# A change to a kernel

A Trainium2 kernel in raw Bass. Each change is traced through the code before it is run; then its result is given, and at the end why.

## The inputs

From the reference program:

~~~python
kernel_name = 'mk_conv_preact_d4_conv_nhwc128_r2_b13b2c'
~~~

The reference program's inputs, by name, type and shape:

~~~text
x: float32 [4, 128, 128, 64]
L0_conv_kernel: float32 [3, 3, 64, 64]
L0_conv_bias: float32 [64]
L0_conv_W: float32 [64, 64]
L1_conv_off_w: float32 [2, 3, 3, 32, 18]
L1_conv_off_b: float32 [2, 18]
L1_conv_dw_w: float32 [2, 3, 3, 1, 288]
L1_conv_dw_b: float32 [2, 288]
L1_conv_pw_w: float32 [2, 1, 1, 288, 32]
L1_conv_pw_b: float32 [2, 32]
L2_conv_Wf: float32 [64, 132]
L2_conv_bf: float32 [132]
L2_conv_k0: float32 [3, 3, 1, 64]
L2_conv_k1: float32 [5, 5, 1, 64]
L2_conv_k2: float32 [7, 7, 1, 64]
L2_conv_Wh: float32 [64, 64]
L2_conv_bh: float32 [64]
L2_conv_gamma: float32 [64]
L2_conv_beta: float32 [64]
L2_conv_Wp: float32 [64, 64]
L2_conv_bp: float32 [64]
L3_conv_ln1_w: float32 [64]
L3_conv_ln1_b: float32 [64]
L3_conv_Wa: float32 [64, 64]
L3_conv_Wb: float32 [64, 64]
L3_conv_Wg: float32 [64, 64]
L3_conv_ln2_w: float32 [64]
L3_conv_ln2_b: float32 [64]
L3_conv_Wf: float32 [64, 64]
~~~

## The kernel

This version passes the check below. Parts that the changes do not touch are left out, as marked.

~~~python
from collections import namedtuple
from contextlib import ExitStack
import numpy as np
import concourse.bass as bass
from concourse import mybir
F32 = mybir.dt.float32
I32 = mybir.dt.int32
U32 = mybir.dt.uint32
ALU = mybir.AluOpType
ACT = mybir.ActivationFunctionType
AX = mybir.AxisListType
ds = bass.ds
NB, H, W, C = 4, 128, 128, 64
P = 128
HP = H // 2
TILE = 4 * W
TB = HP // 4
IT = TB // 2
IMG = HP * W
PADW = W + 2
NSLOT = HP + 1
K9 = 9
G, CG = 2, 32
GK = G * K9
NOFF = GK * 2
KC = K9 * C
MCH = 5
ROWS = 4
# ... lines 29 to 31 left out
PAIR = 2 * CG
TABLE = W * H
NPAIR = G * TABLE + 1
# ... lines 35 to 37 left out
CPAD = 3
CW = W + 2 * CPAD
TOEP = 2 * H - 1
ROOM = 30400
QC = 4
EARLY = 3
MATS = ["ident", "gmean", "cmean", "ccen", "hwmean",
# ... lines 45 to 54 stand in the diff
         Stage(("table", "offsets"), 4, 2, 5))
BEHIND = (Stage(("context_norm", "context_fold"), 1, 1, NORM), Stage(("context",), 2, 4, 3), Stage(("depthwise",), 8, 1, 10),
          Stage(("modulate",), 4, 2, 9), Stage(("operands_norm", "operands_fold"), 1, 1, NORM), Stage(("operands",), 4, 2, 10),
          Stage(("triangle",), 2, 4, 6), Stage(("close",), 4, 2, 11))
STEP = 14
LAST = NB - 1
def shares(b):
    if b == 0:
        plan, alone = [(s, 0) for s in OFFSETS] + [(s, a) for a in range(1, NB) for s in AHEAD], 2
    else:
        plan, alone = [(s, b - 1) for s in BEHIND], 3
# ... lines 66 to 70 left out
def weave(*flows):
    times = [next(f, None) for f in flows]
    while any(t is not None for t in times):
        k = min((t, k) for k, t in enumerate(times) if t is not None)[1]
        times[k] = next(flows[k], None)
def timed(flow, start, span):
    for phase in flow:
# ... lines 78 to 84 stand in the diff
    def leave(stage, b):
        for f in stage.flows:
            if stage.end:
                finish.get(f, lambda b, parts: None)(b, stage.first + stage.steps * stage.parts)
    def alone(stages, b):
        for stage in stages:
            enter(stage, b)
# ... lines 92 to 98 stand in the diff
            elif flows:
                if stage.flows[0] != "depthwise":
                    count = count * 2 // flight(b)
                with eng.Fori(0, count) as i:
                    weave(*(f(b, i) for f in flows))
            leave(stage, b)
# ... lines 105 to 110 stand in the diff
        done = 1
        if b:
            with eng.Fori(1, 2) as i:
                weave(step(n + i, b, i))
            done = 2
        for stage, at in shares(b):
# ... lines 117 to 129 left out
def build(nc, x, mats, vecs, conv_kt, conv_w, off_w, dw_w, pw_w, dw_b, gate_w, base_loc, base_idx, taps,
          out):
    ctx = ExitStack()
    with ctx:
        def sb(name, shape, dt=F32):
            return ctx.enter_context(nc.sbuf_tensor(name, shape, dt))
        def dram(name, shape):
            return nc.dram_tensor(name, shape, F32).ap()
        def sems(*names):
            return tuple(ctx.enter_context(nc.semaphore(n)) for n in names)
        x1 = dram("x1", [P, W + NB * IMG])
        x2 = dram("x2", [P, W + NB * IMG])
        table = [dram(f"table{b}", [NPAIR * PAIR]) for b in range(NB)]
        offs = dram("offs", [NB, W, HP, 2 * NOFF])
# ... lines 144 to 151 left out
        mat = sb("mat", [P, len(MATS), P])
        M = {n: mat[:, i, :] for i, n in enumerate(MATS)}
        vec = sb("vec", [P, len(VECS)])
        V = {n: vec[:, i:i + 1] for i, n in enumerate(VECS)}
        b_off = vec[0:2 * NOFF, VECS.index("b_off"):VECS.index("b_off") + 1]
# ... lines 157 to 161 left out
        offw = sb("offw", [P, 6, 2 * NOFF])
        gw = sb("gw", [P, 8])
        zero = sb("zero", [P, W])
        stats = sb("stats", [P, TB, 6])
        gtmp = sb("gtmp", [P, 5])
        gn = sb("gn", [P, 2])
# ... lines 168 to 170 left out
        S = {"wctx": scaled[:, 0, :], "wq": scaled[:, 1, :], "ccen": scaled[:, 0, :]}
# ... lines 172 to 174 left out
        base0 = sb("base0", [P, ROWS, NOFF])
# ... lines 176 to 190 left out
        stt = [sb(f"stt{i}", [P, MCH, PADW]) for i in range(2)]
        xr = sb("xr", [P, 2, W])
        xs = sb("xs", [P, 2, W])
        dw = gat[0][:, 0, 0:MCH * K9].rearrange("p (m t) -> p m t", m=MCH)
        dwb = gat[0][:, 1, 0:MCH]
        pw = gat[0][:, 2:2 + MCH, :]
        kt = gat[1][0:C, 0:12, :]
        w0 = gat[2][0:C, 0, :]
        N_WK = MCH * 3 * 5 * C
        room = sb("room", [P, ROOM + N_WK])
        wk = room[:, ROOM:ROOM + N_WK].rearrange("p (m x c) -> p m x c", m=MCH, x=3)
        kept_g = room[:, ROOM + N_WK - IMG:ROOM + N_WK]
        at = [0]
# ... lines 204 to 214 left out
        xb = carve(IMG)
        behind_xb = at[0]
        xn = carve(NSLOT, PADW)
        ent, xa = twice(G, 8, 2, CG), twice(4, W + 1)
        oc, ot = carve(TILE), carve(8 * NOFF)
        at[0] = behind_xb
        cs, gs = (several(4, TILE) for _ in range(2))
        at[0] = behind_xb
# ... lines 223 to 226 left out
        at[0] = behind_xb
# ... lines 228 to 231 left out
        at[0] = behind_xb
        ta, tb, aT, so = (several(4, QC, W) for _ in range(4))
        PB = [ctx.enter_context(nc.psum_tensor(f"stage{i}", [P, 512], F32)) for i in range(4)]
        pt = ctx.enter_context(nc.psum_tensor("pt", [P, 4, W], F32))
        wtb = ctx.enter_context(nc.psum_tensor("wtb", [P, 512], F32))
        wt = wtb[:, 0:ROWS * GK * 4].rearrange("p (r k q) -> p r k q", r=ROWS, q=4)
# ... lines 238 to 263 stand in the diff
                dve.wait_ge(composed, 2)
                nc.vector.tensor_copy(b0, PB[2][:, 0:1])
                nc.vector.tensor_tensor(b1, PB[2][:, 6:7], V["b_pw"], ALU.add)
                nc.vector.tensor_tensor(b_p2, PB[2][:, 1:2], V["b_p"], ALU.add)
                nc.vector.tensor_copy(fused[:, 3:7], PB[2][:, 2:6])
# ... lines 269 to 274 stand in the diff
                for i in range(12):
                    mm = nc.tensor.matmul(PB[i // 8][:, (i % 8) * C:(i % 8 + 1) * C], kt[:, i, :], w0[:, 0:C],
                                          start=True, stop=True)
                mm.then_inc(composed, 1)
                nc.tensor.matmul(PB[2][:, 0:1], w0, vec[0:C, 0:1], start=True, stop=True)
                for i, (m, v) in enumerate((("wp", "beta"), ("wa", "ln1_b"), ("wb", "ln1_b"), ("wg", "ln1_b"),
                                            ("wf", "ln2_b"))):
                    nc.tensor.matmul(PB[2][:, i + 1:i + 2], M[m], V[v], start=True, stop=True)
                for m in range(MCH):
                    mm = nc.tensor.matmul(PB[2][:, 6:7], pw[:, m, :], dwb[:, m:m + 1], start=(m == 0),
# ... lines 285 to 292 stand in the diff
            "off_p", "off_b", "off_t", "off_o", "offs_out", "xa_ready", "pix", "entries")
        (right_entries,) = sems("right_entries")
        table_out = sems("table_out0", "table_out1")
        off_in, off_used, chain, idx_given, wt_given, moved, started = sems(
            "off_in", "off_used", "chain", "idx_given", "wt_given", "moved", "started")
        landed = sems(*(f"landed{r}" for r in range(ROWS)))
# ... lines 299 to 305 stand in the diff
        (gates_in,) = sems("gates_in")
        band_in = [sems(*(f"band_in{l}_{u}" for u in range(2))) for l in range(3)]
        ctx_in, mix_out, dw_p, gelu_s, mean_p, glob_s, sums, dw_chain, mixed = (
            sems(f"{n}0", f"{n}1") for n in ("ctx_in", "mix_out", "dw_p", "gelu_s", "mean_p", "glob_s",
                                             "sums", "dw_chain", "mixed"))
        q_p, q_s, m_p, xo_s, m_cen_p, m_sq_s, m_var_p, m_lg_s, m_rs_s, m_y_s, m_o_p, m_added = sems(
            "q_p", "q_s", "m_p", "xo_s", "m_cen_p", "m_sq_s", "m_var_p", "m_lg_s", "m_rs_s", "m_y_s",
            "m_o_p", "m_added")
        ca_in = sems(*(f"ca_in{u}" for u in range(4)))
        t_cen_p, t_sq_s, t_var_p, t_lg_s, t_rs_s, t_y_s, ab_p, g_p, ab_s, g_s = sems(
            "t_cen_p", "t_sq_s", "t_var_p", "t_lg_s", "t_rs_s", "t_y_s", "ab_p", "g_p", "ab_s", "g_s")
        abg_out = sems(*(f"abg_out{u}" for u in range(4)))
        a_turned, aT_s, prod, so_s = sems("a_turned", "aT_s", "prod", "so_s")
        ab_in, s_out = (sems(*(f"{n}{u}" for u in range(4))) for n in ("ab_in", "s_out"))
        c_cen_p, c_sq_s, c_var_p, c_lg_s, c_rs_s, c_y_s, c_o_p, lin_s, res_s = sems(
            "c_cen_p", "c_sq_s", "c_var_p", "c_lg_s", "c_rs_s", "c_y_s", "c_o_p", "lin_s", "res_s")
        s_in, g_in, res_out = (sems(*(f"{n}{u}" for u in range(4))) for n in ("s_in", "g_in", "res_out"))
        def pixel_bank(b, u, cx):
            return banks[2 + cx + (2 if b == 0 and u == 1 else 0)]
# ... lines 325 to 328 left out
        def meeting(eng):
            count = [0]
            def meet():
                count[0] += 1
                eng.drain().then_inc(met, 1)
                eng.wait_ge(met, 4 * count[0])
            return meet
        def xt(t, rows=slice(0, P)):
            return xb[rows, ds(t * TILE, TILE)]
        def window(slot, dx, t):
            return xn[:, ds(4 * t + slot, 4), dx:dx + W]
        def planes(d, b, t, par):
            return d[b].rearrange("c (h r) w -> r c h w", r=2)[par, :, ds(4 * t, 4), :]
        def half(a, par, n=C):
            return a[par * n:(par + 1) * n, :].rearrange("c (h w) -> c h w", w=W)
        def group(d, b, q):
            return d[b, ds(QC * q, QC), :, :].rearrange("c h w -> h c w")
# ... lines 346 to 351 stand in the diff
                            nc.gpsimd.tensor_scalar(wk[:, m, dx, (3 - dy) * C:(4 - dy) * C], pw[:, m, 0:C],
# ... lines 353 to 358 stand in the diff
                        pool.wait_ge(idx_given, v + 1)
                        pool.wait_ge(summed, v + 1)
                        pool.sem_inc(started, 1)
                        for k in range(GK):
                            nc.gpsimd.indirect_dma_start(
                                gat[r][:, k % K9 * G + k // K9, :], None, table[b].rearrange("(n e) -> n e", e=PAIR),
                                bass.IndirectOffsetOnAxis(ap=idx[:, r, k:k + 1], axis=0))\
                                .then_inc(landed[r], 16)
                for b in range(NB):
                    with pool.Fori(b * PER, (b + 1) * PER) as n:
                        step(n, b)
            @block.sync
            def _(sp):
                def load_xb(src):
                    sp.dma_start(xb, src).then_inc(xb_in, 16)
                def conv_norm(b, i):
# ... lines 375 to 381 left out
                def conv(b, i):
# ... lines 383 to 386 left out
                def conv_end(b, parts):
                    sp.wait_ge(x1_out, 16 + 16 * (IT + 1) * (b + 1))
                def table_part(b, i):
# ... lines 390 to 398 left out
                def table_end(b, parts):
                    for u in range(2):
                        sp.wait_ge(table_out[u], 16 * IT * (b + 1) + 1)
                def offsets(b, i):
# ... lines 403 to 473 left out
                def operands(b, i):
# ... lines 475 to 492 left out
                def triangle(b, i):
# ... lines 494 to 503 left out
                def close(b, i):
# ... lines 505 to 513 left out
                    for u in range(flight(b)):
                        n = b * TB + flight(b) * i + u
                        sp.wait_ge(lin_s, n + 1)
                        sp.dma_start(gt[u], g_d[:, ds(n * TILE, TILE)]).then_inc(g_in[u], 16)
# ... lines 518 to 531 stand in the diff
                        store_pairs(n - 1)
                    sp.dma_start(xr[:].rearrange("p a w -> p (a w)"), x1[:, ds(2 * n * W, 2 * W)]).then_inc(xr_in, 16)
                    if not (isinstance(n, int) and n == STEPS - 1):
# ... lines 535 to 543 left out
                        for k in range(ROWS):
                            yield 3 * k + 1
                            bands(ROWS * i + k)
# ... lines 547 to 559 stand in the diff
            def _(act):
                norms = [0]
                meet = meeting(act)
                def norm(b, i):
                    norms[0] += 1
                    yield 9
                    act.wait_ge(gn_var, norms[0])
                    nc.scalar.activation(gtmp[:, 4:5], PB[1][:, 0:1], ACT.Sqrt, bias=eps[:, 0:1])\
                        .then_inc(gn_sdev, 1)
                    yield 11
                    act.wait_ge(gn_done, norms[0])
                def normalise(t, dst):
                    src = xt(t) if len(dst.shape) == 2 else xt(t).rearrange("p (h w) -> p h w", w=W)
                    return nc.scalar.activation(dst, src, ACT.Identity, scale=gn[:, 0:1], bias=gn[:, 1:2])
                def shift(b, i):
                    yield 11
                    act.wait_ge(gn_done, norms[0])
                    act.wait_ge(padded, b + 1)
                    for q in range(4):
                        yield 11 + q
                        with act.Fori(0, TB // 4) as t:
                            nc.scalar.activation(xn[0:C, ds(4 * t + TB * q, 4), 1:W + 1],
                                                 xt(t + TB // 4 * q, slice(0, C)), ACT.Identity,
                                                 scale=gn[0:C, 0:1], bias=gn[0:C, 1:2])\
                                .then_inc(lower, 1)
                            if b:
                                nc.scalar.activation(xn[C:P, ds(4 * t + TB * q + 1, 4), 1:W + 1],
# ... lines 587 to 609 stand in the diff
                        yield 2 * u + 1
                        act.wait_ge(off_p, n + 1)
                        act.wait_ge(off_t, n + 1)
                        nc.scalar.activation(oc[0:2 * NOFF, :], PB[0][0:2 * NOFF, :], ACT.Identity, bias=b_off)\
                            .then_inc(off_b, 1)
                def context(b, i):
                    yield 2
                    for u in range(flight(b)):
                        act.wait_ge(gate_p, b * TB + flight(b) * i + u + 1 + flight(b))
                        act.wait_ge(cx_out[u], 64 * round_of(b, i, u) + 1)
                        nc.scalar.activation(gs[u][0:8, :], banks[2 * u + 1][0:8, :], ACT.Identity,
                                             bias=b_gate2[0:8, :])\
# ... lines 622 to 626 left out
                def depthwise(b, i):
                    j = b * IT + i
                    for l in range(3):
                        yield 3 + 2 * l
                        for u in range(2):
# ... lines 632 to 634 left out
                            dst = cin[l + 1][u][:, :, CPAD:CPAD + W] if l < 2 else c3[u]
# ... lines 636 to 670 left out
                def operands(b, i):
# ... lines 672 to 689 left out
                    for u in range(flight(b)):
                        act.wait_ge(g_p, n(u) + 2)
                        dst = kept_g[:, ds((flight(b) * i + u) * TILE, TILE)] if b == LAST else sg[u]
                        nc.scalar.activation(dst, banks[2 * u + 1], ACT.Sigmoid, bias=bg).then_inc(g_s, 1)
                def triangle(b, i):
# ... lines 695 to 708 left out
                def close(b, i):
# ... lines 710 to 724 left out
                    for u in range(flight(b)):
                        act.wait_ge(res_s, n(u) + 2)
                        act.dma_start(out[:, ds(n(u) * TILE, TILE)], res[u]).then_inc(res_out[u], 16)
                def step(n, b, i):
                    for r in range(ROWS):
# ... lines 730 to 733 left out
                        nc.scalar.activation(stt[r % 2][:, 0:4, 1:W + 1], pt[:], ACT.Copy).then_inc(full_ready, 1)
                        yield 3 * r + 3
                        act.wait_ge(turned, v + 3)
                        nc.scalar.activation(stt[r % 2][0:C, 4, 1:W + 1], pt[0:C, 0, :], ACT.Copy)\
                            .then_inc(st_ready, 1)
                act.sem_inc(so_s, 2)
                for a in (*gelu_s, ab_s, g_s, gate_s):
# ... lines 741 to 756 stand in the diff
                    norms[0] += 1
                    yield 8
                    pe.wait_ge(gn_aggr, norms[0])
                    mm(PB[0][:, 0:1], M["gmean"], gtmp[:, 0:1]).then_inc(gn_mean, 1)
                    yield 9
                    pe.wait_ge(gn_second, norms[0])
                    mm(PB[1][:, 0:1], M["gmean"], gtmp[:, 3:4]).then_inc(gn_var, 1)
                    yield 14
                    pe.wait_ge(gn_done, norms[0])
                def fold(*pairs):
                    def flow(b, i):
                        yield 12
                        pe.wait_ge(gn_done, norms[0])
                        for k, (m, w) in enumerate(pairs):
                            ins = mm(PB[2][0:m, k:k + 1], w, gn[:, 1:2])
# ... lines 772 to 780 stand in the diff
                def conv(b, i):
# ... lines 782 to 787 stand in the diff
                                                   window(k // 3, k % 3, t), start=(k == 0), stop=(k == 5))
                        ins.then_inc(conv_p, 1)
                def table_part(b, i):
                    for u in range(2):
# ... lines 792 to 794 left out
                        for a in (entries, right_entries):
                            pe.wait_ge(a, n + (1 if b == 0 else 2))
                        for cx in range(2):
                            for q in range(4):
# ... lines 799 to 827 stand in the diff
                        n = b * TB + flight(b) * i + u
                        t = flight(b) * i + u
                        pe.wait_ge(gate_s, n - u + 1)
                        pe.wait_ge(ctx_s, n + 1)
                        mm(banks[2 * u], S["wctx"], xt(t)).then_inc(ctx_p, 1)
                        mm(banks[2 * u + 1][0:8, :], gws[:], xt(t)).then_inc(gate_p, 1)
                def depthwise(b, i):
                    j = b * IT + i
                    for l in range(3):
                        yield 3 + 2 * l
                        for u in range(2):
                            if l == 0:
                                pe.wait_ge(ctx_in[u], 16 * j + 16)
                                pe.wait_ge(padded_c, b + 1)
# ... lines 842 to 844 left out
                            for c in range(QC):
                                for dx in range(k):
                                    at = CPAD - k // 2 + dx
                                    ins = nc.tensor.matmul(PB[2 * u + l % 2][:, c * W:(c + 1) * W],
# ... lines 849 to 877 left out
                def operands(b, i):
# ... lines 879 to 927 left out
                            ins = nc.tensor.transpose(banks[2 * u][:, c * W:(c + 1) * W], ta[u][:, c, :], M["ident"])
# ... lines 929 to 969 left out
                        ins = nc.tensor.transpose(pt[:, m, :], srow[r % 2][:, m * P:(m + 1) * P], M["ident"])
                    ins.then_inc(turned_full, 1)
                def turn_rest(r):
                    nc.tensor.transpose(pt[0:C, 0, :], srow[r % 2][:, (MCH - 1) * P:KC], M["ident"])\
                        .then_inc(turned, 1)
                def products(a, block_at, s, chunks, start=False):
                    for m in chunks:
                        kk = P if m < MCH - 1 else C
                        for dx in range(3):
                            ins = nc.tensor.matmul(acc[a][:, 0:W], wk[0:kk, m, dx, block_at * C:block_at * C + P],
# ... lines 980 to 983 left out
                    return nc.tensor.matmul(acc[a][:, 0:W], M["ident"], zero[:], start=start, stop=True,
                                            skip_group_check=True)
                def step(n, b, i):
                    first = isinstance(i, int) and i == 0
# ... lines 988 to 1017 left out
                def start():
                    pe.wait_ge(wk_ready, N_ZERO + MCH * K9)
                    nothing(1, start=True)
                credited = (gate_p, q_p, m_p, m_var_p, t_cen_p, t_var_p, prod, c_cen_p, c_var_p)
                for s in credited:
                    pe.sem_inc(s, 2)
                for s, k in ((pix, 2), (off_t, 1), (turned, 2), (rows_used, 2)):
                    pe.sem_inc(s, k)
                for a, k in ((dw_p[0], 3), (dw_p[1], 3), (g_p, 1), (c_o_p, 1)):
# ... lines 1027 to 1043 stand in the diff
                def reload(b, i):
                    yield 1
                    dve.wait_ge(xb_in, 16 * loads[0] + 16 * i + 16)
                    for u in range(4):
                        tile_stats(4 * i + u)
                def context_norm(b, i):
                    if b < NB - 1:
                        yield from norm(True)
                    else:
                        yield 4
                        loads[0] += EARLY + 1
                        dve.wait_ge(xb_in, 16 * loads[0])
# ... lines 1056 to 1058 left out
                def norm(load):
                    yield 4
                    if load:
                        loads[0] += 1
                        dve.wait_ge(xb_in, 16 * loads[0])
                        for q in range(4):
                            yield 4 + q
                            with dve.Fori(0, TB // 4) as t:
                                tile_stats(t + TB // 4 * q)
                    k = norms[0]
                    norms[0] += 1
                    yield 8
                    dve.wait_ge(gn_tiles, TB * (k + 1))
                    nc.vector.bn_aggr(gtmp[:, 0:2], stats[:]).then_inc(gn_aggr, 1)
                    yield 9
                    dve.wait_ge(gn_aggr, k + 1)
                    dve.wait_ge(gn_mean, k + 1)
                    tt(gtmp[:, 2:3], gtmp[:, 0:1], PB[0][:, 0:1], ALU.subtract).then_inc(gn_diff, 1)
                    dve.wait_ge(gn_diff, 3 * k + 1)
                    tt(gtmp[:, 3:4], gtmp[:, 2:3], gtmp[:, 2:3], ALU.mult).then_inc(gn_diff, 1)
                    dve.wait_ge(gn_diff, 3 * k + 2)
                    tt(gtmp[:, 3:4], gtmp[:, 3:4], gtmp[:, 1:2], ALU.add).then_inc(gn_second, 1)
                    yield 10
                    dve.wait_ge(gn_sdev, k + 1)
                    nc.vector.reciprocal(gn[:, 0:1], gtmp[:, 4:5]).then_inc(gn_diff, 1)
# ... lines 1084 to 1107 stand in the diff
                        t = 2 * i + u
                        dve.wait_ge(conv_p, b * TB + t + 1)
                        stt_(xt(t), PB[u][:], b0, xt(t), ALU.add, ALU.add).then_inc(conv_added, 1)
                        dve.wait_ge(conv_added, b * TB + t + 3)
                        tile_stats(t)
                def table_norm(b, i):
# ... lines 1114 to 1121 stand in the diff
                        yield 2 * u + 2
                        n = b * TB + 2 * i + u
                        dve.wait_ge(table_out[u], 16 * (b * IT + i) + 1)
# ... lines 1125 to 1130 stand in the diff
                        n = b * TB + 2 * i + u
                        dve.wait_ge(offs_out, 16 * n + 1)
                        dve.wait_ge(off_t, n + 2)
                        nc.vector.tensor_copy(ot, PB[1][:, 0:8 * NOFF]).then_inc(off_o, 1)
                def scale(dst, w):
                    return ts(dst, w, gn[:, 0:1], None, ALU.mult)
                def context_fold(b, i):
# ... lines 1138 to 1140 left out
                    scale(gws[:], gw[:]).then_inc(folded, 1)
# ... lines 1142 to 1152 left out
                def context(b, i):
# ... lines 1154 to 1159 left out
                def depthwise_begin(b):
                    for u in range(2):
                        for l in range(3):
                            nc.vector.memset(cin[l][u][:, :, 0:CPAD], 0.0)
                            ins = nc.vector.memset(cin[l][u][:, :, CPAD + W:CW], 0.0)
# ... lines 1165 to 1298 left out
                def row(n, r, give):
# ... lines 1300 to 1307 left out
                    tt(g4, g4, wb, ALU.mult).then_inc(weighted, 1)
# ... lines 1309 to 1314 left out
                    nc.vector.tensor_reduce(srow[r % 2][:].rearrange("p (s c) -> p s c", c=CG),
                                            gat[r][:].rearrange("p s (q c) -> p s c q", q=4), AX.X, ALU.add)\
                        .then_inc(summed, 1)
# ... lines 1318 to 1326 stand in the diff
                def step(n, b, i):
                    last = isinstance(n, int) and n == STEPS - 1
                    yield 0
# ... lines 1330 to 1337 left out
                    if last:
# ... lines 1339 to 1341 left out
                        stt_(xs[:, 0, :], acc[1][:, 0:W], b1, xr[:, 0, :], ALU.add, ALU.add).then_inc(pair_added, 1)
                dve.sem_inc(conv_added, 2)
                dve.sem_inc(off_b, 1)
                dve.sem_inc(entries, 2)
                dve.sem_inc(off_o, 1)
                credited = (ctx_s, xo_s, m_y_s, m_added, t_y_s, aT_s, c_y_s, lin_s)
# ... lines 1348 to 1350 left out
                    dve.sem_inc(s, 1)
                dve.sem_inc(summed, ROWS)
                dve.sem_inc(pair_added, 1)
# ... lines 1354 to 1361 stand in the diff
                       "modulate": modulate, "operands_norm": operands_norm, "operands_fold": operands_fold, "operands": operands,
                       "triangle": triangle, "close": close}, {}, credited)
# ... lines 1364 to 1369 left out
def _layout(inp):
# ... lines 1371 to 1388 left out
    mats = np.stack([const[n] if n in const else _pairs(weights[n]) for n in MATS], axis=1)
# ... lines 1390 to 1396 left out
    vecs = np.zeros((P, len(VECS)), f)
# ... lines 1398 to 1402 left out
    conv_kt = np.zeros((C, 2, 3, 2, 2, C), f)
    ow = inp["L1_conv_off_w"]
    off_w = np.zeros((2, C, 2, 3, 2, NOFF), f)
# ... lines 1406 to 1413 left out
    dw = inp["L1_conv_dw_w"].reshape(G, K9, K9, CG)
    dw_w = np.zeros((MCH * P, K9), f)
    dw_w[:KC] = dw.transpose(2, 0, 3, 1).reshape(KC, K9)
    pw = inp["L1_conv_pw_w"].reshape(G, K9, CG, CG)
    pw_w = np.zeros((MCH * P, 2, G, CG), f)
# ... lines 1419 to 1422 left out
    dw_b = np.zeros((MCH * P,), f)
    dw_b[:KC] = inp["L1_conv_dw_b"].reshape(G, K9, CG).transpose(1, 0, 2).reshape(KC)
    kk = np.arange(K9)
    base_loc = np.zeros((P, ROWS, G, K9, 2), f)
    base_loc[..., 0] = np.arange(P).reshape(P, 1, 1, 1) + (kk % 3 - 1)
    base_loc[..., 1] = np.arange(ROWS).reshape(1, ROWS, 1, 1) + (kk // 3 - 1)
    base_idx = np.zeros((P, ROWS, G, K9), f)
    base_idx[:] = TABLE * np.arange(G).reshape(1, 1, G, 1)
    gate_w = np.zeros((2, C, 2, 4), f)
    gate_w[0, :, 0] = gate_w[1, :, 1] = wf[:, 2 * C:]
    tap_rows = np.zeros((C, NTAP, TOEP), f)
    at = 0
# ... lines 1435 to 1459 left out
~~~

## The check

Each version is built for the chip and then run in the instruction-level simulator with its race detector on. The run must end, and the outputs must be finite and agree with the reference within bounds. A version can fail by a data race, a semaphore race, a deadlock, NaN or inf, wrong values, a read of memory that it has not written, or a refusal by the build. The simulator fills memory that was never written with NaN and refuses most reads of bytes that still belong to an earlier tile.

## Change 1, to the kernel above

~~~diff
--- before.py
+++ after.py
@@ -45,10 +45,17 @@
         "wctx", "wq", "wh", "wp", "wa", "wb", "wg", "wf"]
 VECS = ["b_conv", "b_pw", "b_ctx", "b_q", "b_h", "gamma", "beta", "b_p",
         "ln1_w", "ln1_b", "ln2_w", "ln2_b", "b_off", "b_gate"]
-Stage = namedtuple("Stage", "flows steps parts phases first end", defaults=(0, True))
+Stage = namedtuple("Stage", "flows steps parts phases first end join", defaults=(0, True, True))
 NORM = 15
-PROLOGUE = (Stage(("conv_norm", "shift"), 1, 1, NORM), Stage(("conv",), IT, 1, 3), Stage(("table_norm",), 1, 1, NORM),
-            Stage(("table", "shift_part"), IT, 1, 5), Stage(("offsets",), 1, 1, 5))
+PROLOGUE = (Stage(("conv_norm",), 1, 1, NORM), Stage(("conv", "conv_shift"), IT, 1, 3), Stage(("table_norm",), 1, 1, NORM),
+            Stage(("table", "table_shift"), 2, 1, 5, 0, False),
+            Stage(("table", "table_shift", "first_conv"), 1, 1, 5, 2, False, False),
+            Stage(("table", "table_shift", "first_bias", "first_turn"), 1, 1, 5, 3, False, False),
+            Stage(("table", "table_shift", "first_store"), 1, 1, 5, 4, False, False),
+            Stage(("table", "table_shift", "first_load"), 1, 1, 5, 5, False, False),
+            Stage(("table", "table_shift", "first_index"), 1, 1, 5, 6, False, False),
+            Stage(("table", "table_shift"), 1, 1, 5, 7, True, False))
+SECOND = (Stage(("second_offsets",), 1, 1, 5),)
 OFFSETS = (Stage(("offsets",), 1, 3, 5, first=1), Stage(("offsets",), 2, 2, 5, first=4))
 AHEAD = (Stage(("conv_norm", "shift"), 1, 1, NORM), Stage(("conv",), 2, 3, 3, end=False),
          Stage(("conv",), 1, 2, 3, first=6), Stage(("table_norm", "shift"), 1, 1, NORM),
@@ -78,7 +85,7 @@
         yield start + span * phase
 def drive(eng, meet, step, start, begin, part, finish, credited=()):
     def enter(stage, b):
-        if stage.flows:
+        if stage.flows and stage.join:
             meet()
         for f in stage.flows:
             begin.get(f, lambda b: None)(b)
@@ -92,7 +99,7 @@
             count = stage.steps * stage.parts
             flows = [part[f] for f in stage.flows if f in part]
             if count == 1:
-                weave(*(f(b, 0) for f in flows))
+                weave(*(f(b, stage.first) for f in flows))
             elif stage.flows[0] == "close":
                 for i in range(count * 2 // flight(b)):
                     weave(*(f(b, i) for f in flows))
@@ -105,6 +112,7 @@
     alone(PROLOGUE, 0)
     meet()
     start()
+    alone(SECOND, 0)
     for b in range(NB):
         n = b * PER
         weave(step(n, b, 0))
@@ -238,26 +246,40 @@
         acc = [ctx.enter_context(nc.psum_tensor(f"acc{i}", [P, 512], F32)) for i in range(2)]
         banks = [a[:] for a in (*PB, *acc)] + [pt[:].rearrange("p a w -> p (a w)"), wtb[:]]
         loaded, composed, wk_ready = sems("loaded", "composed", "wk_ready")
-        (xb_in,) = sems("xb_in")
+        (xb_in, gn_tiles) = sems("xb_in", "gn_tiles")
+        x_in = (xb_in, *sems("x_in1", "x_in2"))
+        X_TILES = (0, 6, 12, TB)
         N_LOAD, N_ZERO = 11, 4
         with nc.Block() as block:
             @block.sync
             def _(sp):
-                for dst, src in ((mat[:], mats), (vec[:], vecs), (kt, conv_kt), (w0, conv_w), (offw[:], off_w),
-                                 (gw[:], gate_w), (dw, dw_w), (pw, pw_w), (dwb, dw_b), (base0[:], base_loc),
+                for dst, src in ((kt, conv_kt), (w0, conv_w), (mat[:], mats), (vec[:], vecs), (pw, pw_w), (dwb, dw_b),
+                                 (dw, dw_w), (offw[:], off_w), (gw[:], gate_w), (base0[:], base_loc),
                                  (gbase[:], base_idx)):
                     sp.dma_start(dst, src).then_inc(loaded, 16)
-                sp.dma_start(xb, x[:, 0:IMG]).then_inc(xb_in, 16)
                 sp.wait_ge(loaded, 16 * N_LOAD)
+            @block.scalar
+            def _(act):
+                for q in range(3):
+                    part = slice(X_TILES[q] * TILE, X_TILES[q + 1] * TILE)
+                    act.dma_start(xb[:, part], x[:, part]).then_inc(x_in[q], 16)
+                act.wait_ge(wk_ready, 1)
+                nc.scalar.activation(gtmp[:, 4:5], zero[:, 0:1], ACT.Sqrt, bias=zero[:, 0:1])
             @block.gpsimd
             def _(pool):
-                for t in (wk, zero[:], stt[0][:], stt[1][:]):
+                for t in (zero[:], wk, stt[0][:], stt[1][:]):
                     nc.gpsimd.memset(t, 0.0).then_inc(wk_ready, 1)
                 pool.wait_ge(wk_ready, N_ZERO)
             @block.vector
             def _(dve):
                 nc.vector.memset(eps[:, 0:1], 1e-5)
                 nc.vector.memset(eps[:, 1:2], 1e-3)
+                def piece_stats(q):
+                    dve.wait_ge(x_in[q], 16)
+                    for t in range(X_TILES[q], X_TILES[q + 1]):
+                        nc.vector.bn_stats(stats[:, t:t + 1, :], xb[:, t * TILE:(t + 1) * TILE]).then_inc(gn_tiles, 1)
+                piece_stats(0)
+                piece_stats(1)
                 dve.wait_ge(composed, 1)
                 nc.vector.tensor_copy(cw0[:, 0:8, :], PB[0][:])
                 nc.vector.tensor_copy(cw0[:, 8:12, :], PB[1][:, 0:256])
@@ -269,6 +291,7 @@
                 for m, v in (("wp", "gamma"), ("wa", "ln1_w"), ("wb", "ln1_w"), ("wg", "ln1_w"),
                              ("wf", "ln2_w")):
                     nc.vector.tensor_scalar(M[m], M[m], V[v], None, ALU.mult)
+                piece_stats(2)
             @block.tensor
             def _(pe):
                 pe.wait_ge(loaded, 16 * N_LOAD)
@@ -285,8 +308,8 @@
                                           stop=(m == MCH - 1))
                 mm.then_inc(composed, 1)
         (met,) = sems("met")
-        gn_tiles, gn_aggr, gn_mean, gn_diff, gn_second, gn_var, gn_sdev, gn_done = sems(
-            "gn_tiles", "gn_aggr", "gn_mean", "gn_diff", "gn_second", "gn_var", "gn_sdev", "gn_done")
+        gn_aggr, gn_mean, gn_diff, gn_second, gn_var, gn_sdev, gn_done = sems(
+            "gn_aggr", "gn_mean", "gn_diff", "gn_second", "gn_var", "gn_sdev", "gn_done")
         padded, lower, upper, conv_p, conv_added, x1_out = sems(
             "padded", "lower", "upper", "conv_p", "conv_added", "x1_out")
         off_p, off_b, off_t, off_o, offs_out, xa_ready, pix, entries = sems(
@@ -299,7 +322,7 @@
         weighted, summed, turned, st_ready, rows_used, pair_done, pair_added, xr_in, x2_out = sems(
             "weighted", "summed", "turned", "st_ready", "rows_used", "pair_done", "pair_added", "xr_in", "x2_out")
         turned_full, full_ready = sems("turned_full", "full_ready")
-        padded_c, edges_zeroed = sems("padded_c", "edges_zeroed")
+        (padded_c,) = sems("padded_c")
         bands_out = sems(*(f"bands_out{l}" for l in range(3)))
         folded, shift_p, ctx_p, gate_p, ctx_s, gate_s = sems("folded", "shift_p", "ctx_p", "gate_p", "ctx_s", "gate_s")
         cx_out = sems(*(f"cx_out{u}" for u in range(4)))
@@ -346,6 +369,15 @@
         with nc.Block() as block:
             @block.gpsimd
             def _(pool):
+                def shift_upper(t):
+                    nc.gpsimd.tensor_scalar(xn[C:P, 4 * t + 1:4 * t + 5, 1:W + 1],
+                                            xb[C:P, t * TILE:(t + 1) * TILE].rearrange("p (h w) -> p h w", w=W),
+                                            gn[C:P, 0:1], gn[C:P, 1:2], ALU.mult, ALU.add).then_inc(upper, 1)
+                pool.wait_ge(gn_done, 1)
+                pool.wait_ge(padded, 1)
+                for t in range(TB):
+                    shift_upper(t)
+                pool.wait_ge(upper, TB)
                 for m in range(MCH):
                     for dy in range(3):
                         for dx in range(3):
@@ -353,6 +385,10 @@
                                                     dw[:, m, 3 * dy + dx:3 * dy + dx + 1], None, ALU.mult)\
                                 .then_inc(wk_ready, 1)
                 pool.wait_ge(wk_ready, N_ZERO + MCH * K9)
+                pool.wait_ge(gn_done, 2)
+                for t in range(TB):
+                    shift_upper(t)
+                pool.wait_ge(upper, 2 * TB)
                 def step(n, b):
                     for r in range(ROWS):
                         v = n * ROWS + r
@@ -518,14 +554,22 @@
                 def close_end(b, parts):
                     for u in range(flight(b)):
                         sp.wait_ge(res_out[u], 16 * round_of(b, TB // flight(b), u) + 1)
+                def offsets_one(b, t):
+                    yield 4
+                    sp.wait_ge(off_o, b * TB + t + 2)
+                    sp.dma_start(offs[b, :, 4 * t:4 * t + 4, :].rearrange("w h o -> w (h o)"), ot).then_inc(offs_out, 16)
+                def second_offsets_end(b, parts):
+                    sp.wait_ge(offs_out, 16 * 2 + 1)
+                def first_load(b, i):
+                    yield 0
+                    sp.wait_ge(offs_out, 16 + 1)
+                    load_offsets(0, 0, 0)
                 def load_offsets(n, b, i):
                     sp.dma_start(off[:].rearrange("p r o -> p (r o)"),
                                  offs[b, :, ds(2 * i, 2), :].rearrange("w h o -> w (h o)")).then_inc(off_in, 16)
                 def store_pairs(n):
                     sp.wait_ge(pair_added, 2 * n + 3)
                     sp.dma_start(x2[:, ds(2 * n * W, 2 * W)], xs[:].rearrange("p a w -> p (a w)")).then_inc(x2_out, 16)
-                def start():
-                    load_offsets(0, 0, 0)
                 def step(n, b, i):
                     yield 0
                     if not (isinstance(n, int) and n == 0):
@@ -547,13 +591,16 @@
                 meet = meeting(sp)
                 for a in (*bands_out, offs_out, *cx_out, *mix_out, *abg_out, *s_out, *res_out, *table_out):
                     sp.sem_inc(a, 1)
-                drive(sp, meet, step, start,
+                drive(sp, meet, step, lambda: None,
                       {"depthwise": depthwise_begin, "reload": reload_begin},
                       {"conv_norm": conv_norm, "conv": conv, "table": table_part, "offsets": offsets,
+                       "first_store": lambda b, i: offsets_one(b, 0), "first_load": first_load,
+                       "second_offsets": lambda b, i: offsets_one(b, 1),
                        "reload": reload, "context_norm": context_norm,
                        "context": context, "depthwise": depthwise, "modulate": modulate, "operands": operands,
                        "triangle": triangle, "close": close},
-                      {"conv": conv_end, "table": table_end, "offsets": offsets_end, "context": context_end,
+                      {"conv": conv_end, "table": table_end, "offsets": offsets_end,
+                       "second_offsets": second_offsets_end, "context": context_end,
                        "depthwise": depthwise_end, "operands": operands_end, "triangle": triangle_end,
                        "close": close_end})
             @block.scalar
@@ -587,23 +634,31 @@
                                                      xt(t + TB // 4 * q, slice(C, P)), ACT.Identity,
                                                      scale=gn[C:P, 0:1], bias=gn[C:P, 1:2])\
                                     .then_inc(upper, 1)
-                def shift_part(b, i):
-                    yield 3
+                def lower_part(b, i):
+                    yield 1
                     for u in range(2):
                         nc.scalar.activation(xn[0:C, ds(8 * i + 4 * u, 4), 1:W + 1], xt(2 * i + u, slice(0, C)),
                                              ACT.Identity, scale=gn[0:C, 0:1], bias=gn[0:C, 1:2]).then_inc(lower, 1)
+                def conv_shift_end(b, parts):
+                    act.drain().then_inc(lower, 1)
                 def table_part(b, i):
                     yield 0
                     for u in range(2):
                         act.wait_ge(pix, b * TB + 2 * i + u + 1)
                         normalise(2 * i + u, xa[u][:, :, 0:W]).then_inc(xa_ready, 1)
-                    for u in range(2):
+                    for u in range(2 if b else 0):
                         n = b * TB + 2 * i + u
                         yield 2 * u + 2
                         act.wait_ge(table_out[u], 16 * (b * IT + i) + 1)
                         act.wait_ge(pix, n + 3)
                         src = pixel_bank(b, u, 1).rearrange("p (y g c) -> p g y c", y=8, g=G)
                         nc.scalar.activation(ent[u][:, :, :, 1, :], src, ACT.Copy).then_inc(right_entries, 1)
+                def offsets_one(b, t):
+                    yield 4
+                    act.wait_ge(off_p, b * TB + t + 1)
+                    act.wait_ge(off_t, b * TB + t + 1)
+                    nc.scalar.activation(oc[0:2 * NOFF, :], PB[0][0:2 * NOFF, :], ACT.Identity, bias=b_off)\
+                        .then_inc(off_b, 1)
                 def offsets(b, i):
                     for u in range(2):
                         n = b * TB + 2 * i + u
@@ -741,16 +796,17 @@
                     act.sem_inc(a, 1)
                 act.sem_inc(right_entries, 2)
                 drive(act, meet, step, lambda: None, {"modulate": ln_and_exp, "close": ln_and_exp},
-                      {"conv_norm": norm, "shift": shift, "shift_part": shift_part, "table_norm": norm,
-                       "table": table_part,
+                      {"conv_norm": norm, "shift": shift, "conv_shift": lower_part, "table_norm": norm,
+                       "table_shift": lower_part, "table": table_part,
+                       "first_bias": lambda b, i: offsets_one(b, 0), "second_offsets": lambda b, i: offsets_one(b, 1),
                        "offsets": offsets, "context_norm": norm,
                        "context": context, "depthwise": depthwise, "modulate": modulate, "operands_norm": norm,
-                       "operands": operands, "triangle": triangle, "close": close}, {}, (so_s,))
+                       "operands": operands, "triangle": triangle, "close": close}, {"conv_shift": conv_shift_end}, (so_s,))
             @block.tensor
             def _(pe):
                 meet = meeting(pe)
                 norms = [0]
-                shifts = [0]
+                lowers, uppers = [0], [0]
                 def mm(dst, w, r):
                     return nc.tensor.matmul(dst, w, r, start=True, stop=True)
                 def norm(b, i):
@@ -772,9 +828,13 @@
                         ins.then_inc(shift_p, 1)
                     return flow
                 def shift_end():
-                    shifts[0] += TB
-                    pe.wait_ge(lower, shifts[0])
-                    pe.wait_ge(upper, shifts[0])
+                    lowers[0] += TB
+                    uppers[0] += TB
+                    pe.wait_ge(lower, lowers[0])
+                    pe.wait_ge(upper, uppers[0])
+                def conv_shift_end(b, parts):
+                    lowers[0] += TB + 1
+                    uppers[0] += TB
                 def shift(b, i):
                     yield 14
                     shift_end()
@@ -782,6 +842,9 @@
                     for u in range(2):
                         yield u
                         t = 2 * i + u
+                        if b == 0:
+                            pe.wait_ge(lower, t + 2)
+                            pe.wait_ge(upper, t + 1)
                         pe.wait_ge(conv_added, b * TB + t + 1)
                         for k in range(6):
                             ins = nc.tensor.matmul(PB[u][:], cw0[:, 2 * k:2 * k + 2, :].rearrange("p a c -> p (a c)"),
@@ -799,29 +862,40 @@
                                 ins = nc.tensor.transpose(pixel_bank(b, u, cx)[:, q * P:(q + 1) * P],
                                                           xa[u][:, q, cx:cx + W], M["ident"])
                         ins.then_inc(pix, 1)
+                def conv_offsets(b, t):
+                    pe.wait_ge(off_b, b * TB + t + 1)
+                    for k in range(6):
+                        ins = nc.tensor.matmul(PB[0][0:2 * NOFF, :], offw[:, k, :], window(k // 3, k % 3, t),
+                                               start=(k == 0), stop=(k == 5))
+                    ins.then_inc(off_p, 1)
+                def turn_offsets(b, t):
+                    pe.wait_ge(off_b, b * TB + t + 2)
+                    pe.wait_ge(off_o, b * TB + t + 1)
+                    for q in range(4):
+                        ins = nc.tensor.transpose(PB[1][:, q * 2 * NOFF:(q + 1) * 2 * NOFF],
+                                                  oc[0:2 * NOFF, q * W:(q + 1) * W],
+                                                  M["ident"][0:2 * NOFF, 0:2 * NOFF])
+                    ins.then_inc(off_t, 1)
+                def first_conv(b, i):
+                    yield 4
+                    pe.wait_ge(lower, lowers[0] + 4)
+                    pe.wait_ge(upper, uppers[0] + 4)
+                    conv_offsets(b, 0)
+                def first_turn(b, i):
+                    yield 4
+                    turn_offsets(b, 0)
+                def second_offsets(b, i):
+                    yield 0
+                    conv_offsets(b, 1)
+                    turn_offsets(b, 1)
                 def offsets(b, i):
-                    n = lambda u: b * TB + 2 * i + u
-                    def conv_offsets(u):
-                        pe.wait_ge(off_b, n(u) + 1)
-                        for k in range(6):
-                            ins = nc.tensor.matmul(PB[0][0:2 * NOFF, :], offw[:, k, :],
-                                                   window(k // 3, k % 3, 2 * i + u), start=(k == 0), stop=(k == 5))
-                        ins.then_inc(off_p, 1)
-                    def turn_offsets(u):
-                        pe.wait_ge(off_b, n(u) + 2)
-                        pe.wait_ge(off_o, n(u) + 1)
-                        for q in range(4):
-                            ins = nc.tensor.transpose(PB[1][:, q * 2 * NOFF:(q + 1) * 2 * NOFF],
-                                                      oc[0:2 * NOFF, q * W:(q + 1) * W],
-                                                      M["ident"][0:2 * NOFF, 0:2 * NOFF])
-                        ins.then_inc(off_t, 1)
                     yield 0
-                    conv_offsets(0)
+                    conv_offsets(b, 2 * i)
                     yield 2
-                    turn_offsets(0)
-                    conv_offsets(1)
+                    turn_offsets(b, 2 * i)
+                    conv_offsets(b, 2 * i + 1)
                     yield 4
-                    turn_offsets(1)
+                    turn_offsets(b, 2 * i + 1)
                 def context(b, i):
                     yield 1
                     for u in range(flight(b)):
@@ -1027,17 +1101,18 @@
                     pe.sem_inc(a, k)
                 drive(pe, meet, step, start, {},
                       {"conv_norm": norm, "shift": shift, "conv": conv, "table_norm": norm, "table": table_part,
-                       "offsets": offsets,
+                       "offsets": offsets, "first_conv": first_conv, "first_turn": first_turn,
+                       "second_offsets": second_offsets,
                        "context_norm": norm, "context_fold": fold((P, M["wctx"]), (P, M["wq"]), (8, gw[:])),
                        "context": context, "depthwise": depthwise, "modulate": modulate,
                        "operands_norm": norm, "operands_fold": fold((P, M["ccen"])),
                        "operands": operands, "triangle": triangle, "close": close},
-                      {"shift_part": lambda b, parts: shift_end()}, credited)
+                      {"conv_shift": conv_shift_end, "table_shift": lambda b, parts: shift_end()}, credited)
             @block.vector
             def _(dve):
                 meet = meeting(dve)
                 norms = [0]
-                loads = [0]
+                loads = [1]
                 stt_, tt, ts = nc.vector.scalar_tensor_tensor, nc.vector.tensor_tensor, nc.vector.tensor_scalar
                 def tile_stats(t):
                     nc.vector.bn_stats(stats[:, ds(t, 1), :], xt(t)).then_inc(gn_tiles, 1)
@@ -1084,24 +1159,13 @@
                     dve.wait_ge(gn_diff, 3 * k + 3)
                     stt_(gn[:, 1:2], PB[0][:, 0:1], -1.0, gn[:, 0:1], ALU.mult, ALU.mult).then_inc(gn_done, 1)
                     dve.wait_ge(gn_done, k + 1)
-                def shift(b, i):
-                    for q in range(4 if b == 0 else 0):
-                        yield 11 + q
-                        with dve.Fori(0, TB // 4) as t:
-                            ts(xn[C:P, ds(4 * t + TB * q + 1, 4), 1:W + 1], xt(t + TB // 4 * q, slice(C, P)),
-                               gn[C:P, 0:1], gn[C:P, 1:2], ALU.mult, ALU.add).then_inc(upper, 1)
-                def shift_part(b, i):
-                    yield 3
-                    for u in range(2):
-                        ts(xn[C:P, ds(8 * i + 4 * u + 1, 4), 1:W + 1], xt(2 * i + u, slice(C, P)),
-                           gn[C:P, 0:1], gn[C:P, 1:2], ALU.mult, ALU.add).then_inc(upper, 1)
                 def conv_norm(b, i):
                     yield 0
                     nc.vector.memset(xn[:, :, 0:1], 0.0)
                     nc.vector.memset(xn[:, :, W + 1:W + 2], 0.0)
                     nc.vector.memset(xn[C:P, 0, 1:W + 1], 0.0)
                     nc.vector.memset(xn[0:C, HP, 1:W + 1], 0.0).then_inc(padded, 1)
-                    yield from norm(True)
+                    yield from norm(b > 0)
                 def conv(b, i):
                     for u in range(2):
                         yield u + 1
@@ -1114,8 +1178,7 @@
                     yield 0
                     dve.wait_ge(conv_added, TB * (b + 1) + 2)
                     for u in range(2):
-                        nc.vector.memset(xa[u][:, :, W:W + 1], 0.0).then_inc(edges_zeroed, 1)
-                    dve.wait_ge(edges_zeroed, 2 * b + 2)
+                        nc.vector.memset(xa[u][:, :, W:W + 1], 0.0)
                     yield from norm(False)
                 def table_part(b, i):
                     for u in range(2):
@@ -1125,6 +1188,14 @@
                         dve.wait_ge(pix, n + 3)
                         src = pixel_bank(b, u, 0).rearrange("p (y g c) -> p g y c", y=8, g=G)
                         nc.vector.tensor_copy(ent[u][:, :, :, 0, :], src).then_inc(entries, 1)
+                        if b == 0:
+                            src = pixel_bank(b, u, 1).rearrange("p (y g c) -> p g y c", y=8, g=G)
+                            nc.vector.tensor_copy(ent[u][:, :, :, 1, :], src).then_inc(right_entries, 1)
+                def offsets_one(b, t):
+                    yield 4
+                    dve.wait_ge(offs_out, 16 * (b * TB + t) + 1)
+                    dve.wait_ge(off_t, b * TB + t + 2)
+                    nc.vector.tensor_copy(ot, PB[1][:, 0:8 * NOFF]).then_inc(off_o, 1)
                 def offsets(b, i):
                     for u in range(2):
                         yield 2 * u + 2
@@ -1318,9 +1389,11 @@
                 def next_image(b):
                     nc.vector.tensor_copy(base[:], base0[:]).then_inc(moved, 1)
                     dve.wait_ge(moved, b + 1)
-                def start():
+                def first_index(b, i):
+                    yield 4
                     next_image(0)
                     indices(0)
+                def start():
                     for r in range(ROWS):
                         give_indices(r, r)
                         give_weights(r, r)
@@ -1354,8 +1427,8 @@
                 dve.sem_inc(res_s, 1)
                 drive(dve, meet, step, start,
                       {"depthwise": depthwise_begin},
-                      {"conv_norm": conv_norm, "shift": shift, "shift_part": shift_part, "conv": conv,
-                       "table_norm": table_norm,
+                      {"conv_norm": conv_norm, "conv": conv, "table_norm": table_norm, "first_index": first_index,
+                       "first_store": lambda b, i: offsets_one(b, 0), "second_offsets": lambda b, i: offsets_one(b, 1),
                        "table": table_part, "offsets": offsets,
                        "reload": reload, "context_norm": context_norm, "context_fold": context_fold, "context": context,
                        "depthwise": depthwise,
~~~

### Trace

1. Hunks in order.
- `Stage` gains `join`; PROLOGUE splits the table stage by `first` 0, 2..7; SECOND is added.
- `drive`: `meet()` only if `join`; a count of 1 passes `stage.first`; `alone(SECOND, 0)` follows `start()`.
- First block: `gn_tiles` moves up, x arrives in three pieces on `x_in` from ACT, a `Sqrt` warm-up goes into `gtmp[:, 4:5]`, the zero memset comes first, and DVE takes `bn_stats` per piece.
- `edges_zeroed` is removed.
- Pool: two `shift_upper` passes into `xn[C:P]` (sem `upper`), around the wk build.
- SP: `offsets_one`, `first_load`, `second_offsets_end`.
- ACT: `lower_part`, `conv_shift_end` with a drain on `lower`; right entries skipped for b == 0; `offsets_one`.
- PE: counters `lowers`, `uppers`; conv waits per tile; offsets split into `conv_offsets` and `turn_offsets` (PB[0], PB[1]).
- DVE: `loads = [1]`, shifts removed, right copy for b == 0, `first_index`.

2. Statistics of image 0. `X_TILES = (0, 6, 12, 16)`: each piece waits its own semaphore at 16, so no shared DMA count. Sixteen `bn_stats` bring `gn_tiles` to 16, and `norm` k = 0 waits `TB * (k + 1)` = 16. Conv adds 16, and table_norm waits 32. `xb_in` still holds 16 after the first piece; `loads = [1]` with `norm(b > 0)` makes image 1 wait 32, as before. The counts agree.

3. The ACT warm-up reads `zero[:, 0:1]` after `wk_ready` 1. `zero[:]` is now the first Pool memset, and later memsets follow it on the same queue; the increment fires once all eight cores are done, so 1 means that zero is written. Operands are SBUF fp32 `[128, 1]`, and sqrt(0) is finite. `gtmp[:, 4:5]` is rewritten by ACT in `norm` before DVE reads it.

4. Can PE read `xn` rows before they are written in conv? `window` takes slots 4t to 4t+4. The lower half fills 4t..4t+3 per tile, so slot 4t+4 belongs to tile t+1: `pe.wait_ge(lower, t + 2)`. For t = 0 that is 2; t = 7, 9; t = 15, 17. Only 16 activations exist, and the seventeenth increment is `act.drain().then_inc(lower, 1)` after ACT's loop. ACT has no "conv" part, so its loop waits on nothing from PE and reaches the drain; no hang. Slot 64 for t = 15 is the memset row HP. The upper half fills 4t+1..4t+4, and slot 4t is tile t-1 or the zero row: `upper` t+1 is right, 16 at the last trip.

5. DVE updates `xt(t)` in place while the shifts still read xb: is that ordered? `stt_(xt(t), ...)` waits `conv_p` t+1, and PE raised that after `lower` t+2 and `upper` t+1, which cover both readers of tile t. A chain through PE exists on every trip.

6. Pool's start: `gn_done` 1 and `padded` 1. DVE raises `gn_done` after both columns of gn (it waited `gn_diff` 3k+3). Operands are SBUF, all on partitions 64..127, legal for GpSimd. Could gn be overwritten under the first pass? table_norm follows a conv stage in which PE saw `upper` 16. The second pass waits `gn_done` 2, which DVE raises after `conv_added` 18, so every conv read of `xn` is over. Pool's own waits of 16 and 32 see only Pool increments: ACT first raises `upper` for image 1, after a step that consumes Pool's gathers.

7. Counter totals: `conv_shift_end` on PE gives lowers 17, uppers 16; `shift_end` at the last table stage waits 33 and 32. Actual: 16 + 1 + 16 and 16 + 16. Image 1 adds 16 to each. Since PE waits 32 before the next meeting, reloading xb or gn for image 1 cannot overtake Pool.

8. Trip numbers of the table: the first stage runs i = 0, 1 in `Fori(0, count)` (`count * 2 // flight(b)`; flight's body is not printed, but the old IT trips used the same expression). Singles give 2, 3, 4, 5, 6, 7: eight in all. `table_end` waits `16 * IT * (b + 1) + 1` and runs only at the stage with `end` True. Older single stages keep `first` 0, so the change to `stage.first` leaves them alone.

9. Right entries of image 0 now come from DVE. ACT's credit of 2 precedes the first meeting; DVE then adds one per tile. PE for tile n waits both at n+1, meaning tiles up to n-2 are copied. Tile n reuses the banks of n-2 (2, 3 for u = 0; 4, 5 for u = 1). DVE waits `pix` n+3 and `table_out`, then both copies follow. ACT's later increments for image 1 come after meetings, so no wait has two possible sources.

10. First offsets. Stage i = 2: PE waits `lower` 17+4 and `upper` 16+4, and tile 0 needs lower tiles 0, 1 and upper tile 0. It writes PB[0], while the pixel banks are 2..5. Stage 3: ACT takes `off_p` 1 and `off_t` 1 (credit), and `off_b` becomes 2; PE turns on `off_b` 2 and `off_o` 1 into PB[1]. ACT's table part in that trip needs `pix` 7 and 8, satisfied with the credit of 2 by tiles 0..5; no circle. Stage 4: DVE takes `off_t` 2 and `offs_out` 1, and SP takes `off_o` 2 and stores. Stage 5: SP waits `offs_out` 17, the full DMA count plus credit, and loads rows 0..1, inside tile 0's rows 0..3. Stage 6: DVE builds indices. Every edge points to an earlier stage or an earlier phase.

11. `indices` and its scratch buffers are left out. Printed lines show its call still once, before `give_indices` in `start`, which still follows `meet()` after `table_end`; the gather therefore finds the table stored.

12. SECOND: PE `off_b` 2 then 3, `off_o` 2; ACT `off_p` 2, `off_t` 2; DVE `offs_out` 17, `off_t` 3; SP `off_o` 3, and the end waits 33 = 1 + 32. OFFSETS then starts at i = 1 with `off_b` 3 available. PE's `start` touches acc[1], not PB[0] or PB[1]. All four driving engines run the same extra meeting.

13. The removed `edges_zeroed` wait: PE reads column W of `xa` when cx = 1. Who orders the memset now? For image 0 the table stage has `join` True, and `meet` is `eng.drain().then_inc(met, 1)`, which awaits the memset. For later images, DVE raises `gn_done` after the memsets on an in-order queue, having waited on several of its own later results, and PE's `norm` waits for it. The order survives.

14. wk is built later by Pool from `dw` and `pw` in gat[0]. Pool itself overwrites gat by gathers only after `pool.wait_ge(wk_ready, N_ZERO + MCH * K9)`, and PE `start` waits the same value. Space is unchanged.

15. No fault survives. The riskiest new access is PE's conv reading `xn` while ACT and Pool still fill it and DVE rewrites xb behind them; `pe.wait_ge(lower, t + 2)`, `pe.wait_ge(upper, t + 1)` and the drain increment close it. What remains is uncertainty in the omitted `indices` and SP table lines. The forecast is that the version passes.

Verdict before the run: it passes the check (chance of passing: 84 in 100).

### Result

The version passed the check. It also gave the right result on a Trainium2 chip.

## Why change 1 passed

A near version failed with a data race:

~~~text
RaceCondition: Serialization hazard (Pool instruction with Q7 core 0 reading SBUF partitions 64-79 then Pool instruction with Q7 core 4 reading SBUF partitions 64-79): the earlier instruction is Pool instruction #25 and engine Pool is only synchronized with Pool instructions through #8 when the current instruction issues; two Q7 cores both reading, or both writing, the same 16 SBUF partitions at the same time can corrupt data and hang the Pool engine (seen on trn2 hardware). Make the Pool engine wait for the earlier instruction's completion before it issues the current one.
Earlier instruction:
[cut]
~~~

From that version to this one:

~~~diff
--- before.py
+++ after.py
@@ -378,4 +378,5 @@
                 for t in range(TB):
                     shift_upper(t)
+                pool.wait_ge(upper, TB)
                 for m in range(MCH):
                     for dy in range(3):
@@ -388,4 +389,5 @@
                 for t in range(TB):
                     shift_upper(t)
+                pool.wait_ge(upper, 2 * TB)
                 def step(n, b):
                     for r in range(ROWS):
~~~

The easiest break was on GpSimd itself. `shift_upper` takes operands starting at partition 64 (`xb[C:P, ...]`, `xn[C:P, ...]`), and the Q7 cores are counted from an operand's start, so core 0 serves partitions 64-79. The next work, `nc.gpsimd.tensor_scalar(wk[:, m, dx, ...], pw[:, m, 0:C], ...)`, includes full-height slices for which core 4 serves the same 64-79. Queue order does not hold core 4 back. `pool.wait_ge(upper, TB)` does: `upper` reaches 16 only when all sixteen first-pass instructions have completed.

The near version lacked that wait and `pool.wait_ge(upper, 2 * TB)`. Its message names core 0, then core 4, both reading 64-79, with the Pool engine synchronized only through #8. The blamed pair is likely the last `shift_upper` of the first pass and the first wk instruction, since a later pair would follow `pool.wait_ge(wk_ready, N_ZERO + MCH * K9)`. That wait orders wk before the second pass. The second `upper` wait orders the second pass before the gathers; removing it alone was not run.

The rule, that two Q7 cores must not both read, or both write, the same 16 partitions at once, comes from the message. The Trainium skill's GPSIMD page adds that consecutive Pool instructions are no barrier between cores.

The trace in hindsight. The forecast was right, but its reasons missed the hazard nearest to failing. Step 6 reached the deciding lines, "Pool's own waits of 16 and 32 see only Pool increments", yet tested them only for who increments `upper`; it never asked what they order between Pool instructions starting at 64 and those starting at 0. Step 15 accordingly named PE's reads of `xn` as the riskiest access. Recounted, two sentences are false, without effect on the verdict. Step 7's "Image 1 adds 16 to each" counts one pass only: `AHEAD` has two `shift` stages, each adding 16 to `lower` and `upper`, so image 1 adds 32 to each. Step 10's "Every edge points to an earlier stage or an earlier phase" overlooks two edges within one phase: ACT's `first_bias` raises `off_b` for PE's `first_turn`, and DVE raises `off_o` for SP in `first_store`, all after `yield 4`; no wait runs back, so no circle forms. Steps 8 and 11 leaned on the unprinted `flight` and `indices`; the passing run settles both doubts for this version, and the correct output on the chip agrees.

To carry over. When GpSimd compute moves to operands with a different start partition than its neighbours on that engine, check for a wait on the earlier instructions' completion in between, because another Q7 core may then serve the same 16 partitions.
